# A change to a kernel

A Trainium2 kernel in Tile for eight cores. Each change is traced through the code before it is run; then its result is given, and at the end why.

## The inputs

From the reference program:

~~~python
kernel_name = 'mk_vit_tower_d1_tok_img256_r4_304ad4'
~~~

The reference program's inputs, by name, type and shape, before any split over the cores:

~~~text
x: bfloat16 [4, 64, 64, 64]
L0_tok_conv1_w: bfloat16 [16, 64]
L0_tok_conv1_b: bfloat16 [16]
L0_tok_bn_gamma: bfloat16 [16]
L0_tok_bn_beta: bfloat16 [16]
L0_tok_bn_mean: bfloat16 [16]
L0_tok_bn_var: bfloat16 [16]
L0_tok_conv2_w: bfloat16 [9, 16]
L0_tok_conv2_b: bfloat16 [9]
L0_attn_Wq: bfloat16 [64, 64]
L0_attn_bq: bfloat16 [64]
L0_attn_Wk: bfloat16 [64, 64]
L0_attn_bk: bfloat16 [64]
L0_attn_Wv: bfloat16 [64, 64]
L0_attn_bv: bfloat16 [64]
L0_ffn_router_w: bfloat16 [32, 64]
L0_ffn_router_b: bfloat16 [32]
L0_ffn_W1: bfloat16 [32, 64, 16]
L0_ffn_b1: bfloat16 [32, 16]
L0_ffn_W2: bfloat16 [32, 16, 64]
L0_ffn_b2: bfloat16 [32, 64]
~~~

## The kernel

This version passes the check below.

~~~python
import numpy as np
import ml_dtypes
import concourse.bass as bass
from concourse import mybir
from concourse.libnrt import (
    PhysicalAddress,
    get_dma_mask_from_physical,
    logical_to_physical_core_id,
)
BF = mybir.dt.bfloat16
F32 = mybir.dt.float32
I32 = mybir.dt.int32
AF = mybir.ActivationFunctionType
OP = mybir.AluOpType
AX = mybir.AxisListType.X
ET = mybir.EngineType
BIG = 1e30
S4_LIMIT = (56.0 / 8.0) ** 4
G0_LIMIT = 14.0 ** 2
EPS = 1e-5
NP = 30
LAG = 2
def input_shard_spec():
    return {"x": (("core_a", "core_b"), None, None, None)}
def _consts():
    p = np.arange(128)
    ident = (p[:, None] == p[None, :]).astype(np.float32)
    def shift(d):
        m = np.zeros((128, 128), np.float32)
        for a in range(128):
            b = a + d
            if 0 <= b < 128 and a // 64 == b // 64:
                m[a, b] = 1.0
        return m
    expand = np.zeros((128, 512), np.float32)
    for e in range(32):
        expand[64 + e, e * 16:(e + 1) * 16] = -BIG
        expand[96 + e, e * 16:(e + 1) * 16] = 1.0
    later = np.zeros((128, 512 + 128), np.float32)
    for e in range(32):
        later[96 + e, (e + 1) * 16:512] = -BIG
        later[96 + e, 512 + e] = 1.0
        later[96 + e, 512 + e + 1:544] = -BIG
        later[64 + e, 512 + e] = -BIG
    c = np.concatenate([ident, shift(-1), shift(1), expand, later], axis=1)
    return c.astype(ml_dtypes.bfloat16)
def kernel(tc, ins, outs):
    nc = tc.nc
    out = outs[0]
    x = ins["x"]
    cf_d = nc.inline_tensor(np.tile(np.eye(32, dtype=np.float32), (1, 4)), name="cf32")
    cb_d = nc.inline_tensor(_consts(), name="cbf")
    stage = nc.dram_tensor("stage", [16 * 8 * 2 * 4096], BF)
    pools = [
        tc.tile_pool(name="sb", bufs=1),
        tc.tile_pool(name="wk", bufs=2),
        tc.tile_pool(name="ps", bufs=2, space=bass.MemoryType.PSUM),
    ]
    sb, wk, ps = [p.__enter__() for p in pools]
    def T(name, shape, dt=BF):
        return sb.tile(shape, dt, name=name)
    xC = T("xC", [64, 64, 64])
    xB = T("xB", [128, 16, 64])
    c1T = T("c1T", [64, 32])
    w2s = T("w2s", [9, 17])
    bn = T("bn", [32, 5])
    rp = T("rp", [32, 128], F32)
    cb = T("cb", [128, 1536])
    wqk = T("wqk", [64, 2, 64])
    bq = T("bq", [64, 1])
    wv = T("wv", [128, 64])
    bvb = T("bvb", [128, 64])
    rwT = T("rwT", [64, 32])
    rbb = T("rbb", [128, 32])
    W1x = T("W1x", [128, 640])
    b1b = T("b1b", [128, 512])
    W2s = T("W2s", [128, 5, 64])
    eps = T("eps", [128, 1], F32)
    junk = T("junk", [128, 512])
    c2w = T("c2w", [9, 4, 32])
    wdT = T("wdT", [128, 9, 68])
    ones = T("ones", [128, 1], F32)
    dum = T("dum", [128, 1], F32)
    mhalf = T("mhalf", [128, 4], F32)
    nc.vector.memset(bn[:, 0:1], 1.0)
    nc.vector.memset(bn[:, 1:2], 0.0)
    nc.vector.memset(bn[:, 2:3], 1.0)
    nc.gpsimd.memset(bn[:, 3:5], 0.0)
    nc.gpsimd.memset(W2s[:, 4, :], 0.0)
    nc.vector.memset(c1T[:], 0.0)
    nc.vector.memset(eps[:], EPS)
    nc.vector.memset(junk[:], 0.0)
    def bnv(i):
        return bn[0:16, i:i + 1]
    def bsrc(k):
        return ins["L0_tok_" + k].rearrange("(o z) -> o z", z=1)
    xf = x[0]
    nc.sync.dma_start(xC[:, 0:32, :], xf[:, 0:32, :])
    nc.scalar.dma_start(xC[:, 32:64, :], xf[:, 32:64, :])
    nc.gpsimd.dma_start(rp[:], cf_d[:, :])
    nc.gpsimd.dma_start(bnv(3), bsrc("conv1_b"))
    nc.sync.dma_start(c1T[:, 0:16], ins["L0_tok_conv1_w"].rearrange("o c -> c o"))
    nc.scalar.dma_start(bnv(0), bsrc("bn_var"))
    nc.gpsimd.dma_start(bnv(4), bsrc("bn_mean"))
    nc.sync.dma_start(bnv(1), bsrc("bn_gamma"))
    nc.scalar.dma_start(w2s[:, 0:16], ins["L0_tok_conv2_w"][:, :])
    nc.gpsimd.dma_start(bnv(2), bsrc("bn_beta"))
    pid = nc.sync.partition_id()
    half = nc.sync.snap(pid % 2)
    for a in range(2):
        nc.sync.dma_start(
            xB[a * 64:(a + 1) * 64, :, :],
            xf[bass.ds(half * 32 + a * 16, 16), :, :].rearrange("t h w -> h t w"),
        )
    nc.scalar.dma_start(w2s[:, 16:17], ins["L0_tok_conv2_b"].rearrange("(k z) -> k z", z=1))
    nc.gpsimd.dma_start(cb[:, 0:384], cb_d[:, 0:384])
    nc.sync.dma_start(wqk[:, 0, :], ins["L0_attn_Wq"][:, :])
    nc.sync.dma_start(wqk[:, 1, :], ins["L0_attn_Wk"][:, :])
    nc.gpsimd.dma_start(bq[:], ins["L0_attn_bq"].rearrange("(o z) -> o z", z=1))
    for z in range(2):
        nc.gpsimd.dma_start(wv[64 * z:64 * z + 64, :], ins["L0_attn_Wv"][:, :])
    nc.sync.dma_start(bvb[:], ins["L0_attn_bv"].rearrange("(z k) -> z k", z=1).to_broadcast([128, 64]))
    nc.sync.dma_start(rwT[:], ins["L0_ffn_router_w"].rearrange("e d -> d e"))
    nc.sync.dma_start(rbb[:], ins["L0_ffn_router_b"].rearrange("(z k) -> z k", z=1).to_broadcast([128, 32]))
    nc.sync.dma_start(cb[64:128, 384:1536], cb_d[64:128, 384:1536])
    nc.sync.dma_start(W1x[0:64, 0:512].rearrange("d (e h) -> d e h", h=16), ins["L0_ffn_W1"].rearrange("e d h -> d e h"))
    nc.sync.dma_start(b1b[96:128, :], ins["L0_ffn_b1"].rearrange("(z e) h -> z (e h)", z=1).to_broadcast([32, 512]))
    nc.sync.dma_start(W2s[:, 0:4, :], ins["L0_ffn_W2"].rearrange("(j e) h d -> (e h) j d", j=4))
    nc.sync.dma_start(W2s[0:32, 4, :], ins["L0_ffn_b2"][:, :])
    ident = cb[:, 0:128]
    sh_m = {-1: cb[:, 128:256], 0: cb[:, 0:128], 1: cb[:, 256:384]}
    nc.scalar.activation(dum[:], eps[:], AF.Sqrt)
    nc.gpsimd.memset(mhalf[:], -0.5)
    nc.vector.memset(c2w[:], 0.0)
    nc.vector.memset(wdT[:], 0.0)
    nc.vector.memset(ones[:], 1.0)
    nc.gpsimd.memset(W1x[0:64, 512:640], 0.0)
    def warm(n):
        j_ps = ps.tile([128, 512], F32, name="j_ps", tag="m")
        for _ in range(n):
            nc.tensor.matmul(j_ps[:], junk[:, 0:128], junk[:], start=True, stop=True)
    manual = tc.manual_schedule(engines={ET.PE, ET.Activation, ET.DVE})
    manual.__enter__()
    warm(7)
    sd = T("sd", [32, 1], F32)
    nc.scalar.activation(sd[:], bn[:, 0:1], AF.Sqrt, bias=eps[0:32])
    dmn = T("dmn", [32, 1], F32)
    nc.vector.tensor_tensor(dmn[:], bn[:, 3:4], bn[:, 4:5], OP.subtract)
    sb2 = T("sb2", [32, 2], F32)
    nc.vector.reciprocal(sd[:], sd[:])
    nc.vector.tensor_tensor(sb2[:, 0:1], bn[:, 1:2], sd[:], OP.mult)
    nc.vector.scalar_tensor_tensor(sb2[:, 1:2], dmn[:], sb2[:, 0:1], bn[:, 2:3], OP.mult, OP.add)
    sbp = ps.tile([128, 2], F32, name="sbp", tag="m")
    nc.tensor.matmul(sbp[:], rp[:], sb2[:], start=True, stop=True)
    sbr = T("sbr", [128, 2], F32)
    nc.vector.tensor_copy(sbr[:], sbp[:])
    y_sb = T("y_sb", [128, 16, 2, 64])
    for hh in range(2):
        y_ps = ps.tile([128, 16, 32], F32, name="y_ps", tag="o")
        for g in range(4):
            nc.tensor.matmul(
                y_ps[32 * g:32 * g + 32].rearrange("p w h -> p (w h)"),
                c1T[:],
                xC[:, hh * 32:hh * 32 + 32, 16 * g:16 * g + 16].rearrange("c h w -> c w h"),
                start=True, stop=True, tile_position=(0, 32 * g),
            )
        nc.scalar.activation(
            y_sb[:, :, 0, hh * 32:hh * 32 + 32], y_ps[:],
            AF.Relu, bias=sbr[:, 1:2], scale=sbr[:, 0:1],
        )
        nc.vector.tensor_copy(y_sb[:, :, 1, hh * 32:hh * 32 + 32], y_sb[:, :, 0, hh * 32:hh * 32 + 32])
    nc.vector.tensor_copy(
        c2w[:, :, 0:17], w2s[:].rearrange("k (g o) -> k g o", g=1).to_broadcast([9, 4, 17]))
    w_ps = ps.tile([128, 16], BF, name="w_ps", tag="m")
    nc.tensor.transpose(w_ps[:, 0:9], c2w[:].rearrange("k g o -> k (g o)"), ident[0:9, 0:9])
    c2T = T("c2T", [128, 9])
    nc.vector.tensor_copy(c2T[:], w_ps[:, 0:9])
    wd_ps = [ps.tile([128, 2, 512], F32, name="wd_ps", tag="S") for _ in range(2)]
    for wl in range(16):
        for g in range(4):
            nc.tensor.matmul(
                wd_ps[g // 2][:, g % 2, wl * 9:wl * 9 + 9],
                y_sb[32 * g:32 * g + 17, wl, :, :].rearrange("p a h -> p (a h)"),
                c2T[32 * g:32 * g + 17, :],
                start=True, stop=True, tile_position=(32 * g, 0),
            )
    wdT4 = wdT[:].rearrange("p (i j) w -> p j i w", j=3)
    for gp in range(2):
        src = wd_ps[gp][:, :, 0:144].rearrange("p g (w i j) -> p j i g w", i=3, j=3)
        for j in range(3):
            s0 = 2 + 32 * gp + j - 1
            args = (wdT4[:, j, :, s0:s0 + 32].rearrange("p i (g w) -> p i g w", w=16), src[:, j])
            if (j + gp) % 2:
                nc.scalar.copy(*args)
            else:
                nc.vector.tensor_copy(*args)
    wdS = T("wdS", [128, 2, 204])
    for q, i in enumerate((0, 2)):
        sh_ps = ps.tile([128, 204], F32, name="sh_ps", tag="m")
        nc.tensor.matmul(sh_ps[:], sh_m[i - 1], wdT[:, 3 * i:3 * i + 3, :].rearrange("p a w -> p (a w)"), start=True, stop=True)
        nc.scalar.copy(wdS[:, q, :], sh_ps[:])
    def wslice(i, j):
        if i == 1:
            return wdT[:, 3 + j:4 + j, 2:66]
        return wdS[:, i // 2, j * 68 + 2:j * 68 + 66].rearrange("p (a w) -> p a w", a=1)
    wT = T("wT", [64, 2, 2, 64])
    AA = T("AA", [128, 128])
    AT = T("AT", [64, 64])
    g08 = T("g08", [128, 1], F32)
    nrm = T("nrm", [64, 2], F32)
    fli = T("fli", [1, 1], I32)
    def weights():
        tq = ps.tile([64, 2, 64], BF, name="tq", tag="m")
        for z in range(2):
            nc.tensor.transpose(tq[:, z, :], wqk[:, z, :], ident[0:64, 0:64])
        for z in range(2):
            nc.scalar.copy(wT[:, :, z, :], tq[:])
        wq2 = wT[:, 0, :, :].rearrange("p a d -> p (a d)")
        wk2 = wT[:, 1, :, :].rearrange("p a d -> p (a d)")
        a_ps = ps.tile([128, 260], F32, name="a_ps", tag="m")
        nc.tensor.matmul(a_ps[:, 0:128], wq2, wk2, start=True, stop=True)
        nc.tensor.matmul(a_ps[:, 192:193], wk2, bq[:], start=True, stop=True)
        nc.tensor.matmul(a_ps[0:64, 128:192], wT[:, 1, 0, :], wT[:, 0, 0, :], start=True, stop=True)
        nc.scalar.copy(AA[:], a_ps[:, 0:128])
        nc.scalar.activation(g08[:], a_ps[:, 192:193], AF.Copy, scale=0.125)
        nc.scalar.copy(AT[:], a_ps[0:64, 128:192])
        n_ps = ps.tile([64, 64], F32, name="n_ps", tag="m")
        nc.tensor.matmul(n_ps[:], AT[:], AT[:], start=True, stop=True)
        nsq = T("nsq", [64, 64], F32)
        nc.scalar.activation(nsq[:], n_ps[:], AF.Square, accum_out=nrm[:, 0:1])
        nc.scalar.activation(nrm[:, 1:2], g08[0:64], AF.Square, scale=8.0)
        f_ps = ps.tile([1, 2], F32, name="f_ps", tag="m")
        nc.tensor.matmul(f_ps[:], ones[0:64], nrm[:], start=True, stop=True)
        f_sb = T("f_sb", [1, 2], F32)
        nc.scalar.copy(f_sb[:], f_ps[:])
        return f_sb
    def flags(f_ps):
        flf = T("flf", [1, 2], F32)
        nc.vector.tensor_scalar(flf[:, 0:1], f_ps[:, 0:1], S4_LIMIT, None, OP.is_gt)
        nc.vector.tensor_scalar(flf[:, 1:2], f_ps[:, 1:2], G0_LIMIT, None, OP.is_gt)
        nc.vector.tensor_tensor(fli[:], flf[:, 0:1], flf[:, 1:2], OP.max)
    xh = T("xh", [128, 16, 64])
    xr = T("xr", [128, 16, 64])
    cc_cm = tc.collective(
        replica_groups=[list(range(8))],
        shared_outs=[xr[:], stage[:]],
        sems=7,
    )
    cc = cc_cm.__enter__()
    def route(arm, r):
        node = arm.node_id_4 & 1
        base = arm.logical - arm.logical % 8
        ph = logical_to_physical_core_id(base + r, node, trn_type="TRN2")
        pa = PhysicalAddress.from_phys(ph)
        return pa, get_dma_mask_from_physical(arm.pa.phys, ph)
    def send(hf):
        sl = slice(hf * 8, hf * 8 + 8)
        for arm in tc.SwitchCoreId([ET.Pool], n=256):
            pa, mask = route(arm, (arm.logical % 8) ^ 1)
            cc.remote_dma(
                xr[:, sl, :], xh[:, sl, :], remote_sem=cc.sems[hf],
                pid=pa.pnc, routing_id=pa.rid, dma_engine_mask=mask,
            )
    def recv(hf):
        sl = slice(hf * 8, hf * 8 + 8)
        for arm in tc.SwitchCoreId([ET.Pool], n=256):
            pa, mask = route(arm, (arm.logical % 8) ^ 1)
            cc.wait_inc(cc.sems[hf], bin(mask).count("1"), acquire=[xr[:, sl, :]])
    CH = [(0, 4), (4, 4), (8, 4), (12, 2), (14, 2)]
    outv = out.rearrange("b (k a t h) w -> (b k a) t (h w)", k=2, a=2, t=16)
    y_all = T("y_all", [128, 16, 64])
    def gather(c):
        t0, nt = CH[c]
        tsl = slice(t0, t0 + nt)
        st = stage[t0 * 65536:(t0 + nt) * 65536].rearrange("(r a t h w) -> r a t h w", r=8, a=2, t=nt, w=64)
        for arm in tc.SwitchCoreId([ET.Pool, ET.SP], n=256):
            r = arm.logical % 8
            if r == 0:
                inc = 0
                for q in range(1, 8):
                    node = arm.node_id_4 & 1
                    base = arm.logical - arm.logical % 8
                    pq = logical_to_physical_core_id(base + q, node, trn_type="TRN2")
                    inc += bin(get_dma_mask_from_physical(pq, arm.pa.phys)).count("1")
                for a in range(2):
                    nc.sync.dma_start(
                        outv[a, tsl, :].rearrange("t (h w) -> h t w", w=64),
                        y_all[64 * a:64 * a + 64, tsl, :],
                    )
                cc.wait_inc(cc.sems[2 + c], inc, acquire=[stage[t0 * 65536:(t0 + nt) * 65536]])
                nc.sync.dma_start(
                    outv[2:16, tsl, :].rearrange("r t e -> r (t e)"),
                    st[1:8].rearrange("r a t h w -> (r a) (t h w)"),
                )
            else:
                pa, mask = route(arm, 0)
                cc.remote_dma(
                    st[r].rearrange("a t h w -> a h t w"),
                    y_all[:, tsl, :], remote_sem=cc.sems[2 + c],
                    pid=pa.pnc, routing_id=pa.rid, dma_engine_mask=mask,
                )
    hres = T("hres", [128, 16, 64], F32)
    xT = T("xT", [128, 16, 128])
    Va = T("Va", [128, 32, 65])
    G = T("G", [128, 16, 128])
    osb = T("osb", [128, 16, 65], F32)
    nc.gpsimd.memset(Va[:, :, 64:65], 1.0)
    nc.gpsimd.memset(osb[:], 0.0)
    def bc(ap, n, m=64):
        return ap.rearrange("p (t z) -> p t z", z=1).to_broadcast([128, n, m])
    def values(hf, base):
        k0 = base // 2 + 4 * hf
        vp = [ps.tile([128, 4, 64], F32, name="vp", tag="m") for _ in range(2)]
        for k in range(4):
            for r in range(2):
                rs = slice(64 * r, 64 * r + 64)
                nc.tensor.matmul(vp[r][:, k, :], xT[rs, k0 + k, :], wv[rs, :], start=True, stop=True, tile_position=(64 * r, 0))
        Vv = Va[:, 2 * k0:2 * k0 + 8, 0:64].rearrange("p (k r) d -> p r k d", r=2)
        for r in range(2):
            nc.vector.tensor_tensor(
                Vv[:, r], vp[r][:],
                bvb[:].rearrange("p (a d) -> p a d", a=1).to_broadcast([128, 4, 64]), OP.add)
    def queries(hf, c, act):
        gp = [ps.tile([128, 2, 128], F32, name="gp", tag="m") for _ in range(2)]
        t0 = 8 * hf + 4 * c
        Gv = G[:, t0:t0 + 4, :].rearrange("p (k r) q -> p r k q", r=2)
        k0 = t0 // 2
        for r in range(2):
            rs = slice(64 * r, 64 * r + 64)
            nc.tensor.matmul(
                gp[r][:].rearrange("p k q -> p (k q)"), AA[rs, :],
                xT[rs, k0:k0 + 2, :].rearrange("p k q -> p (k q)"), start=True, stop=True, tile_position=(64 * r, 0))
        for r in range(2):
            args = (Gv[:, r], gp[r][:])
            if act and r == 0:
                nc.scalar.activation(*args, AF.Identity, bias=g08[:], scale=0.125)
            else:
                nc.vector.tensor_scalar(*args, 0.125, g08[:], OP.mult, OP.add)
    ORDER = [(1, 1), (1, 0), (0, 1), (0, 0), (2, 1), (2, 0), (1, 2), (0, 2), (2, 2)]
    POOL = ((1, 2), (2, 2))
    def products(hf, which, prs):
        t0 = hf * 8
        for i, j in ORDER:
            if ((i, j) in POOL) != which:
                continue
            pr = prs[(i, j)] = wk.tile([128, 8, 64], BF, name="pr", bufs=18)
            eng = nc.gpsimd if which else nc.vector
            eng.tensor_tensor(pr[:], xB[:, t0:t0 + 8, :], wslice(i, j).to_broadcast([128, 8, 64]), OP.mult)
            yield
    def accumulate(prs):
        h_ps = ps.tile([128, 8, 64], F32, name="h_ps", tag="o")
        for _ in accumulate_steps(prs, h_ps):
            pass
        return h_ps
    def accumulate_steps(prs, h_ps):
        for n, (i, j) in enumerate(ORDER):
            lo, hi = (0, 64) if j == 1 else ((0, 63) if j == 0 else (1, 64))
            ol = lo - (j - 1)
            nc.tensor.matmul(
                h_ps[:, :, ol:ol + hi - lo], sh_m[1 - i], prs[(i, j)][:, :, lo:hi],
                start=(n == 0), stop=(n == 8), skip_group_check=True,
            )
            yield
    def centre(h_ps, n):
        nmu = wk.tile([128, n], F32, name="nmu")
        nc.vector.tensor_reduce(nmu[:], h_ps, AX, OP.add)
        nc.vector.tensor_scalar(nmu[:], nmu[:], -1.0 / 64, None, OP.mult)
        xc = wk.tile([128, n, 64], BF, name="xc")
        nc.vector.tensor_tensor(xc[:], h_ps, bc(nmu[:], n), OP.add)
        return xc
    P = {}
    o_t = {}
    def qk(c, u):
        t0, nt = CH[c]
        m = 4 // nt
        s = ps.tile([128, 2, 512], F32, name="s", tag="S")
        for k in range(m):
            for r in range(2):
                rs = slice(64 * r, 64 * r + 64)
                nc.tensor.matmul(
                    s[:, r, k * 512 // m:(k + 1) * 512 // m], xT[rs, u * m + k, :],
                    G[rs, t0:t0 + nt, :].rearrange("p t q -> p (t q)"), start=True, stop=True, tile_position=(64 * r, 0))
        p = wk.tile([128, 2, 512], BF, name="p", bufs=NP)
        nc.scalar.activation(p[:], s[:], AF.Exp)
        P[(c, u)] = p
    def pv(c, u, start, stop):
        t0, nt = CH[c]
        m = 4 // nt
        if start:
            o_t[c] = [ps.tile([128, nt, 65], F32, name="o_ps", tag="o") for _ in range(2)]
        p = P.pop((c, u))
        for k in range(m):
            for z in range(2):
                for t in range(nt):
                    for r in range(2):
                        rs = slice(64 * r, 64 * r + 64)
                        q0 = (k * nt + t) * 128
                        nc.tensor.matmul(
                            o_t[c][r][:, t, :], p[rs, z, q0:q0 + 128], Va[rs, 2 * (u * m + k) + z, :],
                            start=(start and k == 0 and z == 0 and t == 0), stop=(stop and k == m - 1 and z == 1),
                            tile_position=(64 * r, 0), skip_group_check=True)
    def bias1():
        nc.gpsimd.tensor_copy(W1x[64:96, 0:512], cb[64:96, 384:896])
        nc.gpsimd.tensor_copy(W1x[64:128, 512:640], cb[64:128, 1408:1536])
        nc.gpsimd.tensor_tensor(W1x[96:128, 0:512], b1b[96:128, :], cb[96:128, 384:896], OP.mult)
        nc.gpsimd.tensor_tensor(W1x[96:128, 0:512], W1x[96:128, 0:512], cb[96:128, 896:1408], OP.add)
    def collect(c):
        t0, nt = CH[c]
        o = osb[:, t0:t0 + nt, :]
        for r in range(2):
            nc.vector.tensor_tensor(o, o, o_t[c][r][:], OP.add)
    def ffn(c, last):
        t0, nt = CH[c]
        tsl = slice(t0, t0 + nt)
        o = osb[:, tsl, :]
        li = wk.tile([128, nt], F32, name="li")
        nc.vector.reciprocal(li[:], o[:, :, 64])
        h2 = wk.tile([128, nt, 64], F32, name="h2")
        nmu = wk.tile([128, nt], F32, name="nmu2")
        for t in range(nt):
            nc.vector.scalar_tensor_tensor(
                h2[:, t, :], o[:, t, 0:64], li[:, t:t + 1], hres[:, t0 + t, :], OP.mult, OP.add, accum_out=nmu[:, t:t + 1])
        nc.vector.tensor_scalar(nmu[:], nmu[:], -1.0 / 64, None, OP.mult)
        xc = wk.tile([128, nt, 64], BF, name="xc2")
        nc.vector.tensor_tensor(xc[:], h2[:], bc(nmu[:], nt), OP.add)
        sq = wk.tile([128, nt, 64], F32, name="sq2")
        var = wk.tile([128, nt], F32, name="var2")
        std = wk.tile([128, nt], F32, name="std")
        rs = wk.tile([128, nt], F32, name="rs2")
        if not last:
            yield
            yield
        X2 = wk.tile([128, nt, 128], BF, name="X2")
        tp = ps.tile([64, nt, 128], BF, name="tp2", tag="m")
        for t in range(nt):
            nc.tensor.transpose(tp[:, t, :], xc[:, t, :], ident)
        if last:
            nc.scalar.activation(sq[:], xc[:], AF.Square)
            nc.vector.tensor_reduce(var[:], sq[:], AX, OP.add)
            nc.scalar.copy(X2[0:64], tp[:])
            nc.scalar.activation(std[:], var[:], AF.Sqrt, bias=eps[:], scale=1.0 / 64)
        else:
            nc.gpsimd.tensor_tensor(sq[:], xc[:], xc[:], OP.mult)
            nc.vector.tensor_copy(X2[0:64], tp[:])
            yield
            nc.vector.tensor_reduce(var[:], sq[:], AX, OP.add)
            nc.gpsimd.tensor_scalar(var[:], var[:], 1.0 / 64, EPS, OP.mult, OP.add)
            nc.gpsimd.tensor_tensor(rs[:], var[:], mhalf[:, 0:nt], OP.pow)
            yield
            yield
            nc.vector.tensor_tensor(std[:], var[:], rs[:], OP.mult)
        lg = wk.tile([128, nt, 32], F32, name="lg")
        nc.vector.tensor_tensor(
            lg[:], rbb[:].rearrange("p (t z) -> p t z", t=1).to_broadcast([128, nt, 32]), bc(std[:], nt, 32), OP.mult)
        lp = ps.tile([128, nt, 32], F32, name="lp", tag="m")
        for t in range(nt):
            nc.tensor.matmul(lp[:, t, :], X2[0:64, t, :], rwT[:], start=True, stop=True)
        nc.vector.tensor_tensor(lg[:], lp[:], lg[:], OP.add)
        if last:
            nc.vector.reciprocal(rs[:], std[:])
        mx = wk.tile([128, nt], F32, name="mxl")
        nc.vector.tensor_reduce(mx[:], lg[:], AX, OP.max)
        oh = wk.tile([128, nt, 2, 32], BF, name="oh")
        nc.vector.tensor_tensor(oh[:, :, 0, :], lg[:], bc(mx[:], nt, 32), OP.is_lt)
        for t in range(nt):
            nc.vector.tensor_scalar(oh[:, t, 1, :], lg[:, t, :], mx[:, t:t + 1], std[:, t:t + 1], OP.is_ge, OP.mult)
        if not last:
            yield
            yield
        tpo = ps.tile([64, nt, 128], BF, name="tpo", tag="m")
        for t in range(nt):
            nc.tensor.transpose(tpo[:, t, :], oh[:, t, :, :].rearrange("p a e -> p (a e)"), ident)
        if last:
            hn = nt // 2
            nc.scalar.copy(X2[64:128, 0:hn], tpo[:, 0:hn])
            nc.vector.tensor_copy(X2[64:128, hn:nt], tpo[:, hn:nt])
        else:
            nc.vector.tensor_copy(X2[64:128], tpo[:])
        hid = wk.tile([128, 5, nt * 128], BF, name="hid")
        for j in range(5):
            if not last:
                yield
            if last:
                hp = ps.tile([128, nt * 128], F32, name="hpl", tag="S")
            else:
                hp = ps.tile([128, nt * 128], F32, name="hp", tag="m")
            nc.tensor.matmul(hp[:], W1x[:, j * 128:(j + 1) * 128], X2[:].rearrange("p t q -> p (t q)"), start=True, stop=True)
            if last and j % 2 == 0:
                nc.scalar.activation(hid[:, j, :], hp[:], AF.Relu)
            else:
                nc.vector.tensor_scalar(hid[:, j, :], hp[:], 0.0, None, OP.max)
        if not last:
            yield
            yield
        op = ps.tile([128, nt, 64], F32, name="op", tag="m")
        for t in range(nt):
            for j in range(5):
                nc.tensor.matmul(op[:, t, :], hid[:, j, t * 128:(t + 1) * 128], W2s[:, j, :], start=(j == 0), stop=(j == 4), skip_group_check=True)
        if not last:
            yield
        yo = wk.tile([128, nt, 64], F32, name="yo")
        for t in range(nt):
            nc.vector.scalar_tensor_tensor(yo[:, t, :], op[:, t, :], rs[:, t:t + 1], h2[:, t, :], OP.mult, OP.add)
        nc.vector.tensor_tensor(y_all[:, tsl, :], yo[:], h2[:], OP.max)
        gather(c)
    pr0, pr1 = {}, {}
    for _ in products(0, True, pr0):
        pass
    for _ in products(1, True, pr1):
        pass
    for _ in products(0, False, pr0):
        pass
    p1 = products(1, False, pr1)
    h0 = accumulate(pr0)
    warm(2)
    f_ps = weights()
    warm(6)
    next(p1)
    sums = T("sums", [128, 2, 4], F32)
    var0 = T("var0", [128, 2, 4], F32)
    xc0 = T("xc0", [128, 2, 4, 64])
    sq0 = T("sq0", [128, 2, 4, 64], F32)
    for z in range(2):
        nc.vector.tensor_reduce(sums[:, z], h0[:, 4 * z:4 * z + 4, :], AX, OP.add)
    for z in range(2):
        nc.vector.tensor_scalar(sums[:, z], sums[:, z], -1.0 / 64, None, OP.mult)
    for z in range(2):
        nc.vector.tensor_tensor(xc0[:, z], h0[:, 4 * z:4 * z + 4, :], bc(sums[:, z], 4), OP.add)
        nc.scalar.activation(sq0[:, z], xc0[:, z], AF.Square)
    for z in range(2):
        nc.vector.tensor_reduce(var0[:, z], sq0[:, z], AX, OP.add)
        nc.scalar.activation(var0[:, z], var0[:, z], AF.Sqrt, bias=eps[:], scale=1.0 / 64)
    nc.scalar.activation(dum[:], eps[:], AF.Exp)
    for z in range(2):
        nc.vector.reciprocal(var0[:, z], var0[:, z])
        nc.vector.tensor_tensor(xh[:, 4 * z:4 * z + 4, :], xc0[:, z], bc(var0[:, z], 4), OP.mult)
    send(0)
    def keys(src, t0, base, act):
        k0 = (base + t0) // 2
        tp = ps.tile([128, 2, 128], BF, name="tp", tag="m")
        for k in range(2):
            nc.tensor.transpose(tp[:, k, :], src[:, t0 + 2 * k:t0 + 2 * k + 2, :].rearrange("p t d -> p (t d)"), ident)
        if act:
            nc.scalar.copy(xT[:, k0:k0 + 2, :], tp[:])
        else:
            nc.vector.tensor_copy(xT[:, k0:k0 + 2, :], tp[:])
    keys(xh, 0, 0, False)
    queries(0, 0, True)
    keys(xh, 4, 0, True)
    def head1():
        queries(0, 1, False)
        next(p1)
        yield
        nc.vector.tensor_copy(hres[:, 0:8, :], h0[:])
        for _ in p1:
            pass
        yield
        values(0, 0)
        yield
        h1 = ps.tile([128, 8, 64], F32, name="h_ps", tag="o")
        acc = accumulate_steps(pr1, h1)
        for n in range(3):
            for _ in range(3):
                next(acc)
            yield
        yield
        xc = centre(h1[:], 8)
        sq = wk.tile([128, 8, 64], BF, name="sq")
        nc.vector.tensor_tensor(sq[:], xc[:], xc[:], OP.mult)
        var = wk.tile([128, 8], F32, name="var")
        rs = wk.tile([128, 8], F32, name="rs")
        nc.vector.tensor_reduce(var[:], sq[:], AX, OP.add)
        nc.vector.tensor_copy(hres[:, 8:16, :], h1[:])
        for z in range(2):
            zs = slice(4 * z, 4 * z + 4)
            nc.gpsimd.tensor_scalar(var[:, zs], var[:, zs], 1.0 / 64, EPS, OP.mult, OP.add)
            nc.gpsimd.tensor_tensor(rs[:, zs], var[:, zs], mhalf[:], OP.pow)
            nc.vector.tensor_tensor(xh[:, 8 + 4 * z:12 + 4 * z, :], xc[:, zs, :], bc(rs[:, zs], 4), OP.mult)
        send(1)
        for _ in range(5):
            yield
        for t0 in (8, 12):
            keys(xh, t0, 0, False)
            yield
        values(1, 0)
        yield
        queries(1, 0, False)
        yield
        queries(1, 1, False)
        flags(f_ps)
    def partner(hf):
        recv(hf)
        for t0 in (0, 4):
            keys(xr, 8 * hf + t0, 16, False)
            yield
        values(hf, 16)
    side = []
    def run_side():
        for g in list(side):
            try:
                next(g)
            except StopIteration:
                side.remove(g)
    def nun(c):
        return 4 * CH[c][1]
    pend = [(c, u) for c in range(len(CH)) for u in range(nun(c))]
    order = [(0, k) for k in range(4)] + [(1, k) for k in range(4)]
    order += [(c, k) for c in (0, 1) for k in range(8, 12)]
    order += [(0, k) for k in range(4, 8)] + [(0, k) for k in range(12, 16)]
    rest1 = [(1, k) for k in range(4, 8)] + [(1, k) for k in range(12, 16)]
    rest2 = [(2, k) for k in range(16)]
    for a, b in zip(rest1, rest2):
        order += [a, b]
    order += rest2[8:] + [(c, u) for c in (3, 4) for u in range(nun(c))]
    pvs = sorted(order, key=lambda f: f[0])
    first = {}
    lastu = {}
    for f in pvs:
        first.setdefault(f[0], f)
        lastu[f[0]] = f
    pend = list(pvs)
    born = {}
    hold = [0]
    def drain(n):
        f = pend.pop(0)
        pv(*f, f == first[f[0]], f == lastu[f[0]])
        if f == lastu[f[0]]:
            collect(f[0])
            side.append(ffn(f[0], f[0] == len(CH) - 1))
            hold[0] = n + 2
    side.append(head1())
    for n, (c, u) in enumerate(order):
        qk(c, u)
        born[(c, u)] = n
        for _ in range(0 if n < 12 else 2):
            if pend and n >= hold[0] and born.get(pend[0], n) <= n - LAG:
                drain(n)
        if n == 4:
            side.append(partner(0))
        if n == 12:
            bias1()
        if n == 16:
            side.append(partner(1))
        run_side()
    nc.scalar.activation(dum[:], eps[:], AF.Sqrt)
    while pend:
        drain(0)
    while side:
        run_side()
    manual.__exit__(None, None, None)
    cc_cm.__exit__(None, None, None)
    for p in reversed(pools):
        p.__exit__(None, None, None)
~~~

## The check

Each version is built for the chip and then run in the instruction-level simulator with its race detector on. The run must end, and the outputs must be finite and agree with the reference within bounds. A version can fail by a data race, a semaphore race, a deadlock, NaN or inf, wrong values, a read of memory that it has not written, or a refusal by the build. The simulator fills memory that was never written with NaN and refuses most reads of bytes that still belong to an earlier tile. Tile gives a tile its slot at its first write; tiles of one tag take their slots in the order in which the code first writes them, while other ready work may be reordered; a deadlock over slots is found when the kernel is built.

## Change 1, to the kernel above

~~~diff
--- before.py
+++ after.py
@@ -53,7 +53,7 @@
     stage = nc.dram_tensor("stage", [16 * 8 * 2 * 4096], BF)
     pools = [
         tc.tile_pool(name="sb", bufs=1),
-        tc.tile_pool(name="wk", bufs=2),
+        tc.tile_pool(name="wk", bufs=3),
         tc.tile_pool(name="ps", bufs=2, space=bass.MemoryType.PSUM),
     ]
     sb, wk, ps = [p.__enter__() for p in pools]
@@ -427,73 +427,78 @@
         var = wk.tile([128, nt], F32, name="var2")
         std = wk.tile([128, nt], F32, name="std")
         rs = wk.tile([128, nt], F32, name="rs2")
+        lg = wk.tile([128, nt, 32], F32, name="lg")
+        X2 = wk.tile([128, nt, 128], BF, name="X2")
+        hn = nt // 2
+        def spread():
+            nc.vector.tensor_tensor(
+                lg[:], rbb[:].rearrange("p (t z) -> p t z", t=1).to_broadcast([128, nt, 32]), bc(std[:], nt, 32), OP.mult)
         if not last:
-            yield
-            yield
-        X2 = wk.tile([128, nt, 128], BF, name="X2")
+            nc.gpsimd.tensor_tensor(sq[:], xc[:], xc[:], OP.mult)
+            yield
+            yield
+            yield
         tp = ps.tile([64, nt, 128], BF, name="tp2", tag="m")
         for t in range(nt):
             nc.tensor.transpose(tp[:, t, :], xc[:, t, :], ident)
         if last:
             nc.scalar.activation(sq[:], xc[:], AF.Square)
+            nc.scalar.copy(X2[0:64], tp[:])
             nc.vector.tensor_reduce(var[:], sq[:], AX, OP.add)
-            nc.scalar.copy(X2[0:64], tp[:])
             nc.scalar.activation(std[:], var[:], AF.Sqrt, bias=eps[:], scale=1.0 / 64)
+            spread()
+            yield
         else:
-            nc.gpsimd.tensor_tensor(sq[:], xc[:], xc[:], OP.mult)
+            nc.vector.tensor_reduce(var[:], sq[:], AX, OP.add)
             nc.vector.tensor_copy(X2[0:64], tp[:])
-            yield
-            nc.vector.tensor_reduce(var[:], sq[:], AX, OP.add)
             nc.gpsimd.tensor_scalar(var[:], var[:], 1.0 / 64, EPS, OP.mult, OP.add)
             nc.gpsimd.tensor_tensor(rs[:], var[:], mhalf[:, 0:nt], OP.pow)
             yield
             yield
             nc.vector.tensor_tensor(std[:], var[:], rs[:], OP.mult)
-        lg = wk.tile([128, nt, 32], F32, name="lg")
-        nc.vector.tensor_tensor(
-            lg[:], rbb[:].rearrange("p (t z) -> p t z", t=1).to_broadcast([128, nt, 32]), bc(std[:], nt, 32), OP.mult)
+            spread()
         lp = ps.tile([128, nt, 32], F32, name="lp", tag="m")
         for t in range(nt):
             nc.tensor.matmul(lp[:, t, :], X2[0:64, t, :], rwT[:], start=True, stop=True)
         nc.vector.tensor_tensor(lg[:], lp[:], lg[:], OP.add)
-        if last:
-            nc.vector.reciprocal(rs[:], std[:])
         mx = wk.tile([128, nt], F32, name="mxl")
         nc.vector.tensor_reduce(mx[:], lg[:], AX, OP.max)
         oh = wk.tile([128, nt, 2, 32], BF, name="oh")
         nc.vector.tensor_tensor(oh[:, :, 0, :], lg[:], bc(mx[:], nt, 32), OP.is_lt)
         for t in range(nt):
             nc.vector.tensor_scalar(oh[:, t, 1, :], lg[:, t, :], mx[:, t:t + 1], std[:, t:t + 1], OP.is_ge, OP.mult)
-        if not last:
+        if last:
+            nc.vector.reciprocal(rs[:], std[:])
+        else:
             yield
             yield
         tpo = ps.tile([64, nt, 128], BF, name="tpo", tag="m")
         for t in range(nt):
             nc.tensor.transpose(tpo[:, t, :], oh[:, t, :, :].rearrange("p a e -> p (a e)"), ident)
         if last:
-            hn = nt // 2
             nc.scalar.copy(X2[64:128, 0:hn], tpo[:, 0:hn])
             nc.vector.tensor_copy(X2[64:128, hn:nt], tpo[:, hn:nt])
+            yield
         else:
             nc.vector.tensor_copy(X2[64:128], tpo[:])
         hid = wk.tile([128, 5, nt * 128], BF, name="hid")
         for j in range(5):
-            if not last:
+            if last:
+                hp = ps.tile([128, nt * 128], F32, name="hpl", tag="m" if j in (2, 4) else "S")
+            else:
                 yield
-            if last:
-                hp = ps.tile([128, nt * 128], F32, name="hpl", tag="S")
-            else:
                 hp = ps.tile([128, nt * 128], F32, name="hp", tag="m")
             nc.tensor.matmul(hp[:], W1x[:, j * 128:(j + 1) * 128], X2[:].rearrange("p t q -> p (t q)"), start=True, stop=True)
             if last and j % 2 == 0:
                 nc.scalar.activation(hid[:, j, :], hp[:], AF.Relu)
             else:
                 nc.vector.tensor_scalar(hid[:, j, :], hp[:], 0.0, None, OP.max)
-        if not last:
-            yield
-            yield
         op = ps.tile([128, nt, 64], F32, name="op", tag="m")
         for t in range(nt):
+            if not last and t % 2 == 0:
+                yield
+                if t == 0:
+                    yield
             for j in range(5):
                 nc.tensor.matmul(op[:, t, :], hid[:, j, t * 128:(t + 1) * 128], W2s[:, j, :], start=(j == 0), stop=(j == 4), skip_group_check=True)
         if not last:
@@ -605,13 +610,10 @@
         return 4 * CH[c][1]
     pend = [(c, u) for c in range(len(CH)) for u in range(nun(c))]
     order = [(0, k) for k in range(4)] + [(1, k) for k in range(4)]
-    order += [(c, k) for c in (0, 1) for k in range(8, 12)]
+    order += [(0, k) for k in range(8, 12)] + [(1, k) for k in range(8, 12)]
     order += [(0, k) for k in range(4, 8)] + [(0, k) for k in range(12, 16)]
-    rest1 = [(1, k) for k in range(4, 8)] + [(1, k) for k in range(12, 16)]
-    rest2 = [(2, k) for k in range(16)]
-    for a, b in zip(rest1, rest2):
-        order += [a, b]
-    order += rest2[8:] + [(c, u) for c in (3, 4) for u in range(nun(c))]
+    order += [(1, k) for k in range(4, 8)] + [(1, k) for k in range(12, 16)]
+    order += [(c, u) for c in range(2, len(CH)) for u in range(nun(c))]
     pvs = sorted(order, key=lambda f: f[0])
     first = {}
     lastu = {}
@@ -626,7 +628,7 @@
         pv(*f, f == first[f[0]], f == lastu[f[0]])
         if f == lastu[f[0]]:
             collect(f[0])
-            side.append(ffn(f[0], f[0] == len(CH) - 1))
+            side.insert(0, ffn(f[0], f[0] == len(CH) - 1))
             hold[0] = n + 2
     side.append(head1())
     for n, (c, u) in enumerate(order):
~~~

### Trace

1. The diff, hunk by hunk.
   - `wk` goes from `bufs=2` to `bufs=3`; `pr` (18) and `p` (30) keep their own counts.
   - `ffn`: `lg`, `X2` and `hn` are made early and `spread()` wraps the `lg` product. In the non-last path the Pool `sq` moves before three yields, the `var` reduce comes before the `X2` copy, and the later yields number two. The last path gains one yield after `spread()` and one after the `tpo` copies.
   - `reciprocal(rs)` of the last path moves behind `oh`. `hpl` uses tag "m" for j 2 and 4, otherwise "S". The `op` yields move inside the t loop.
   - `order`: chunk 1 is finished before chunk 2 starts.
   - `side.insert(0, ...)`: the newest `ffn` runs first.

2. Space for the third `wk` copy. Bytes per partition of one copy: `hid` 5120; `xc`, `sq`, `h2`, `sq2`, `X2`, `yo` 1024 each (6144); `xc2`, `lg`, `oh` 512 each (1536); the rest are small vectors. That is about 13 KiB more. The explicit pools take 18 + 60 KiB, three copies about 39 KiB, and `sb` about 57 KiB (largest: `xC` 8 KiB; `y_sb`, `hres`, `xT`, `Va`, `G`, `osb` about 4 KiB each). The sum is near 174 KiB against the roughly 208 KiB that the Trainium skill's SBUF page calls usable. There is ample room.

3. PSUM. "m" has 2 slots of one bank, "o" 2 of one bank, "S" 2 of two banks: 8 banks. The new "m" `hpl` has nt = 2, [128, 256] F32 = 1024 B, within one bank. No slot grows.

4. The new `order` by hand. n 0-3 is (0,0..3), 4-7 is (1,0..3), 8-11 is (0,8..11), 12-15 is (1,8..11), 16-23 is the rest of chunk 0, 24-31 the rest of chunk 1, 32-47 chunk 2, 48-55 chunk 3, 56-63 chunk 4. Does every `qk` find its `xT`? `head1` writes `xT` 4-7 at n = 12 and 13, `partner(0)` writes 8-11 at n = 4 and 5, `partner(1)` writes 12-15 at n = 16 and 17. The first readers are n = 16, 8 and 20. `G` for chunks 2 and 3/4 is written at n = 15 and 16 and first read at n = 32. `Va` for k 12-15 comes at n = 18, and its first `pv`, (0,12), at n = 22. Every operand has its writer earlier in program order.

5. Drains. Chunk 0: two a step for n 12-15, then one a step from n = 18 as `LAG` admits; (0,15) is taken at n = 25, hold 27. Chunk 1 runs from n = 27 at two a step and ends at n = 34, hold 36. Chunk 2: two at 36, two at 37, then one a step, ending at 49. Chunk 3 runs 51 to 57. Chunk 4 starts at 59; (4,6) and (4,7) remain for the `while pend` loop. Live `p` tiles stay far below 30 (about 11 at n = 26). Each `o_t` pair starts after the previous `collect`, so "o" does not block.

6. Can `op`, now half written across a yield, deadlock against the two-tile users of "m", `values` and `queries`? Of these, `values` needs both slots at once. `head1` ends at n = 16 and `partner(1)` at n = 18; `ffn(0)` first runs at n = 25. They never overlap.

7. `ffn` against `ffn` on "m". A non-last `ffn` started at step s does: `tp2` at s+3, `lp` at s+5, `tpo` at s+7, `hp` at s+8 to s+12, `op` t 0-1 at s+14, t 2-3 at s+15, `yo` at s+16.
   - `ffn(0)`, s = 25: `op` is held from n = 39 to 41. `ffn(1)`, s = 34, runs before it in each round: `lp` at 39, nothing at 40, `tpo` at 41. Each takes one slot, read in the same step. One slot is enough.
   - `ffn(1)` holds `op` at 48-50; `ffn(2)`, s = 49, needs no "m" tile before 52.
   - `ffn(2)` holds `op` from n = 63 over the end of the loop. That needs a closer look.

8. The tail. After n = 63 `side` is [ffn4, ffn3, ffn2].
   - Round 1: `ffn4` writes `tp2` in the second "m" slot; the ACT copy into `X2` frees it. `ffn3` (s = 57, so s+7) writes `tpo` there; a DVE copy frees it. `ffn2` does t 2-3 into its `op`.
   - Round 2: `ffn4` takes `lp`, freed by the DVE add, then `tpo`, freed by ACT and DVE copies. `ffn3` does `hp` j = 0. `ffn2` reads `op` in `yo` and frees it.
   - Round 3: `ffn4` goes through `hpl` S, S, m, S, m, each read at once on ACT or DVE, then `op`.
   
   Would a slot wait point forward? Each tile after `op` needs only the slot just freed by an earlier line. Were slots strictly rotated, `tpo` of `ffn3` would land on the held `op`; Tile allocates from the free pool, so it takes the released one. No cycle.

9. SBUF `wk` slots. Three `ffn` are alive in the tail: 2, 3, 4. `ffn(3)` and `ffn(4)` reuse the slots of `ffn(0)`, finished at n = 41, and of `ffn(1)`, finished at n = 50. The early `tile()` calls for `lg` and `X2` reserve nothing until first write. Three copies cover three lives.

10. Read before write. `sq` is written by Pool from `xc` before the reduce; the engine crossing is a tracked tile dependency. In the last path ACT runs Square, `X2` copy, Sqrt; DVE's reduce sits between by dependency, and `spread()` after the Sqrt reads `std`. `rs` of the last path is written after `oh` and read only in `yo`. `X2[64:128]` is written before any `W1x` product. Pool touches only SBUF operands here, so the PSUM ban does not apply.

11. Does splitting the `op` groups over a yield spoil accumulation? The Trainium skill's PSUM page says `first_mm` clears the bits of a whole bank, not the data. Each t runs its five j in a row, complete before the next start, and the yields fall between t values. No group stays open and the held bank has no other writer.

12. Gathers. Their order is 0, 1, 2, 4, 3, the same on all cores. Core 0's SP waits on `cc.sems[6]` before `cc.sems[5]`, but each chunk has its own semaphore and stage slice, and senders do not wait for core 0's gathers. No increment can meet the wrong wait.

13. Weighing. The arithmetic is only reordered. The riskiest new access is `op` of `ffn(2)`, held half written while `ffn(4)` and `ffn(3)` use "m"; the same-step copies such as `nc.scalar.copy(X2[0:64], tp[:])` free the other slot each time. The forecast is that the version passes.

Verdict before the run: it passes the check (chance of passing: 87 in 100).

### Result

The version passed the check.

## Why change 1 passed

A near version deadlocked:

~~~text
concourse.bass_interp.DeadlockException: Deadlock detected!
Tile h2_3975 (needed by I-3977, InstTensorScalarPtr from kernel.py::421) is waiting for a slot of tag 'h2' (without tag= or offset=, a tile's tag is its name) of pool 'wk' (bufs=2); all of that tag's slots are held by h2_3132, h2_3739.
If the tiles on a line above must be live at the same time, raise bufs= for their tag or give some of them another tag.
Core 0, ins I-3978, InstTensorScalarPtr from kernel.py::421 deadlocked waiting for instruction I-3977, InstTensorScalarPtr from kernel.py::421 to start in instruction I-3978
[cut]
~~~

From that version to this one:

~~~diff
--- before.py
+++ after.py
@@ -54,5 +54,5 @@
     pools = [
         tc.tile_pool(name="sb", bufs=1),
-        tc.tile_pool(name="wk", bufs=2),
+        tc.tile_pool(name="wk", bufs=3),
         tc.tile_pool(name="ps", bufs=2, space=bass.MemoryType.PSUM),
     ]
~~~

The weak place is the tail, where three `ffn` bodies are alive. `h2` is written in an `ffn`'s first segment and last read by `nc.vector.tensor_tensor(y_all[:, tsl, :], yo[:], h2[:], OP.max)`. By the loop, `ffn(2)` starts at n = 49 and `ffn(3)` at n = 57. The added yield puts `ffn(2)`'s `yo` 16 segments after its start, in round 2 after the loop. `side.insert(0, ...)` lets `ffn(4)` write its `h2` first in round 1. So three `h2` tiles are live at once, under `manual_schedule` with DVE.

With `bufs=2` the near version stopped there: `h2_3975` waits while `h2_3132` and `h2_3739` hold both slots (by the count above, chunks 4, 2 and 3). The releasing reads stand later on the same DVE stream than I-3977. `bufs=3`, the only differing line, gives the third slot. The rule is the message's: tiles of one tag that must be live together need that many slots.

In the parent, `bufs=2` sufficed: `ffn(2)` reached `yo` one segment earlier, in round 1, and `side.append` ran it before `ffn(4)`, freeing a slot. Either change alone would bring three lives (not run).

On a chip. No chip run of this version is shown, and a pass in the simulator leaves that open.

The trace in hindsight. The forecast was right. Step 9 decided it: it counted `ffn` 2, 3 and 4 alive in the tail and set three `wk` copies against them; the near version's message confirms that two are too few. It did not name `h2`, the tag that stopped. Step 7's timetable, given for any non-last `ffn`, is false for `ffn(3)`: with nt = 2 it has no t 2-3 segment and reaches `yo` at s+15, which changes no conclusion. The pass settles, for the simulator, step 8's doubt over the half-written `op` in tag "m" and step 12's gather order 0, 1, 2, 4, 3. Step 13 ranked `op` as the riskiest, while the near version's deadlock shows the `wk` slots were the tight place. Step 8's remark that a freed slot is taken, not a rotated one, follows Tile's free pool.

To carry over. When yields are added to generators or the newest one is run first under a fixed engine order, count, at the tail too, how many bodies lie between first write and last read of each tag, and compare that with its `bufs`.
